# Placement of the residual-tile prefetch within the attention loop of a fused attention and FFN kernel

A Trainium2 kernel in raw Bass for eight cores, reviewed for correctness before it was run.

## The reference

~~~python
import numpy as np
import jax
import jax.numpy as jnp
def _softmax(x, axis=-1):
    return jax.nn.softmax(x, axis=axis)
def _gelu(x):
    return jax.nn.gelu(x, approximate=True)
def _silu(x):
    return jax.nn.silu(x)
def _sigmoid(x):
    return jax.nn.sigmoid(x)
def _layernorm(x, axis=-1, eps=1e-5):
    m = jnp.mean(x, axis=axis, keepdims=True)
    v = jnp.var(x, axis=axis, keepdims=True)
    return (x - m) / jnp.sqrt(v + eps)
def _scatter_add(tgt, idx, src, axis=0):
    return tgt.at[idx].add(src)
def _segment_sum(src, seg, n):
    return jax.ops.segment_sum(src, seg, n)
kernel_name = 'mk_sandwich_d1_jaxref_1024_bdba94'
def setup_inputs(seed: int = 0):
    np.random.seed(seed)
    _w = jnp.asarray
    def _L0_attn_setup():
        import jax, jax.numpy as jnp
        import numpy as np
        B, S, H = (8, 2048, 1024)
        key = jax.random.key(seed)
        k1, k2, k3 = jax.random.split(key, 3)
        x = jax.random.normal(k1, (B, S, H), dtype=jnp.float32)
        W_qkv = jax.random.normal(k2, (3 * H, H), dtype=jnp.float32) / np.sqrt(H)
        W_out = jax.random.normal(k3, (H, H), dtype=jnp.float32) / np.sqrt(H)
        return {'x': x, 'W_qkv': W_qkv, 'W_out': W_out}
    _L0_attn_in = _L0_attn_setup()
    def _L0_ffn_setup():
        import jax, jax.numpy as jnp
        import numpy as np
        NUM_EXPERTS = 8
        TOP_K = 2
        key = jax.random.key(seed)
        ks = jax.random.split(key, 4)
        B, S, H, F = (4, 4096, 1024, 4096)
        x = jax.random.normal(ks[0], (B, S, H), dtype=jnp.float32)
        router_w = jax.random.normal(ks[1], (H, NUM_EXPERTS), dtype=jnp.float32) * 0.02
        w1 = jax.random.normal(ks[2], (H, F), dtype=jnp.float32) * 0.02
        b1 = jnp.zeros((F,), dtype=jnp.float32)
        w2 = jax.random.normal(ks[3], (F, H), dtype=jnp.float32) * 0.02
        b2 = jnp.zeros((H,), dtype=jnp.float32)
        return {'x': x, 'router_w': router_w, 'w1': w1, 'b1': b1, 'w2': w2, 'b2': b2}
    _L0_ffn_in = _L0_ffn_setup()
    _d = {
        "L0_attn_x": _L0_attn_in["x"],
        "L0_attn_W_qkv": _L0_attn_in["W_qkv"],
        "L0_attn_W_out": _L0_attn_in["W_out"],
        "L0_ffn_router_w": _L0_ffn_in["router_w"],
        "L0_ffn_w1": _L0_ffn_in["w1"],
        "L0_ffn_b1": _L0_ffn_in["b1"],
        "L0_ffn_w2": _L0_ffn_in["w2"],
        "L0_ffn_b2": _L0_ffn_in["b2"],
    }
    _x0 = _d["L0_attn_x"]
    _d["L0_attn_x"] = jax.random.normal(jax.random.fold_in(jax.random.key(seed), 1), (4, 4096, 1024), dtype=_x0.dtype)
    del _x0
    return _d
def reference(L0_attn_x, L0_attn_W_qkv, L0_attn_W_out, L0_ffn_router_w, L0_ffn_w1, L0_ffn_b1, L0_ffn_w2, L0_ffn_b2):
    def _L0_attn_ref(x, W_qkv, W_out):
        import jax, jax.numpy as jnp
        import numpy as np
        B, S, H = (8, 2048, 1024)
        h = x.shape[-1]
        scale = 1.0 / np.sqrt(h).astype(np.float32)
        y = jnp.einsum('bsh,oh->bso', x, W_qkv).reshape(*x.shape, 3)
        q, k, v = (y[..., 0], y[..., 1], y[..., 2])
        scores = jnp.einsum('bqh,bkh->bqk', q, k) * scale
        attn = jax.nn.softmax(scores, axis=-1)
        ctx = jnp.einsum('bqk,bkh->bqh', attn, v)
        out = jnp.einsum('bsh,oh->bso', ctx, W_out)
        return out
    def _L0_ffn_ref(x, router_w, w1, b1, w2, b2):
        import jax, jax.numpy as jnp
        import numpy as np
        NUM_EXPERTS = 8
        TOP_K = 2
        B, S, H = x.shape
        xt = x.reshape(-1, H)
        router_logits = jnp.matmul(xt, router_w)
        router_probs = jax.nn.softmax(router_logits, axis=-1)
        top_k_probs, top_k_indices = jax.lax.top_k(router_probs, TOP_K)
        top_k_probs = top_k_probs / jnp.sum(top_k_probs, axis=-1, keepdims=True)
        one_hot = jax.nn.one_hot(top_k_indices, NUM_EXPERTS, dtype=xt.dtype)
        combine = jnp.einsum('tk,tke->te', top_k_probs, one_hot)
        expert_out = jnp.matmul(jax.nn.gelu(jnp.matmul(xt, w1) + b1), w2) + b2
        out = expert_out * jnp.sum(combine, axis=-1, keepdims=True)
        return out.reshape(B, S, H)
    x = L0_attn_x
    x = x + _layernorm(_L0_attn_ref(_layernorm(x, axis=-1), L0_attn_W_qkv, L0_attn_W_out), axis=-1)
    x = x + _layernorm(_L0_ffn_ref(_layernorm(x, axis=-1), L0_ffn_router_w, L0_ffn_w1, L0_ffn_b1, L0_ffn_w2, L0_ffn_b2), axis=-1)
    return x
~~~

## The kernel before

This version failed with a data race:

~~~text
RaceCondition: Single-core race (core 0)
WRITE(xf0_58) without proper synchronization with prior op WRITE(xf0_58) that updates yGp17 to 48, but this WRITE only waited on yGp17 >= 32. Both are SDMA packets (numbered per (queue, engine) ring, over the whole run, in the order their producers registered them): prior is packets on SWDGE queue 0 (qPoolDynamic) engines 0,1,2,3,4,5,6,7,8,9,10,11,12,13,14,15 (#65 on engine 0); current is packets on SWDGE queue 0 (qPoolDynamic) engines 0,1,2,3,4,5,6,7,8,9,10,11,12,13,14,15 (#70 on engine 0): same ring (engine 0), but no packet from #65 up to (not including) #70 carries DMB or WB, and a bit on  [cut]
Prior Instruction I-636 :  PL DMACopy out=[dt.float32@xf0_58_set:[[1024, 128], [1, 1024]]] in=[dt.float32@xo_set:[[1024, 128], [1, 1024]]] queue=qPoolDynamic mode=Copy oob_is_err=True cce_op=AluOpType.bypass single_packet=False ant_dge_precooked=False  update:S[yGp17]+=16
Current Instruction I-646 :  PL DMACopy out=[dt.float32@xf0_58_set:[[1024, 128], [1, 1024]]] in=[dt.float32@xo_set+393216:[[1024, 128], [1, 1024]]] queue=qPoolDynamic mode=Copy oob_is_err=True cce_op=AluOpType.bypass single_packet=False ant_dge_precooked=False  update:S[yGp22]+=16
~~~

~~~python
import numpy as np
import ml_dtypes
import concourse.bass as bass
import concourse.mybir as mybir
from concourse.bass_utils import run_bass_kernel_spmd
F32 = mybir.dt.float32
BF16 = mybir.dt.bfloat16
AF = mybir.ActivationFunctionType
ALU = mybir.AluOpType
AX = mybir.AxisListType.X
XBAR = True
H = 1024
HC = 8
TQ = 2048
NQT = 16
NQG = 4
TKV = 4096
NKT = 32
FF = 4096
NFC = 32
ENGINES = ("sync", "gpsimd", "vector", "scalar", "tensor")
SEM_OF = {"vector": "vS", "scalar": "sS", "tensor": "tS", "gpsimd": "gS"}
RING = {"sync": ("ySy", 16), "gpsimd": ("yGp", 24)}
SEM_NAMES = (["vS", "sS", "tS", "gS"]
             + [f"ySy{i}" for i in range(16)]
             + [f"yGp{i}" for i in range(24)])
class Queues:
    def __init__(self):
        self.items = {e: [] for e in ENGINES}
        self.count = {n: 0 for n in SEM_NAMES}
        self.issued = {"sync": 0, "gpsimd": 0}
    def put(self, eng, fn, after=(), sig=True):
        name = SEM_OF[eng] if sig else None
        if sig:
            self.count[name] += 1
        self.items[eng].append((tuple(t for t in after if t), fn, name, 1))
        return (name, self.count[name]) if sig else None
    def dma(self, eng, fn, after=()):
        base, size = RING[eng]
        k = self.issued[eng]
        self.issued[eng] += 1
        name = f"{base}{k % size}"
        turn = [(name, self.count[name])] if self.count[name] else []
        self.count[name] += 16
        self.items[eng].append((tuple(t for t in after if t) + tuple(turn),
                                fn, name, 16))
        return (name, self.count[name])
    def now(self, eng):
        n = SEM_OF[eng]
        return (n, self.count[n]) if self.count[n] else None
    def emit(self, block, sems):
        for eng in ENGINES:
            def body(e, items=self.items[eng]):
                seen = {}
                for after, fn, name, inc in items:
                    for s, v in after:
                        if v > seen.get(s, 0):
                            e.wait_ge(sems[s], v)
                            seen[s] = v
                    ins = fn(e)
                    if name is not None:
                        ins.then_inc(sems[name], inc)
            getattr(block, eng)(body)
def build_program():
    nc = bass.Bass("TRN2", target_bir_lowering=False)
    def dram(name, shape, dt, kind="ExternalInput"):
        return nc.dram_tensor(name, shape, dt, kind=kind).ap()
    xo = dram("xo", [TQ, H], F32)
    xr = dram("xr", [TQ, H], F32)
    wq = dram("wq", [H, H], F32)
    wk = dram("wk", [H, H], F32)
    wv = dram("wv", [H, H], F32)
    wo = dram("wo", [H, H], F32)
    w1 = dram("w1", [H, FF], F32)
    w2 = dram("w2", [FF, H], F32)
    b1r = dram("b1r", [128, 32], F32)
    b2t = dram("b2t", [128, H], F32)
    rwr = dram("rwr", [128, 64], F32)
    idb = dram("idb", [128, 128], BF16)
    y = dram("y", [TQ, H], F32, "ExternalOutput")
    qs = dram("qs", [NQT, 128, H], BF16, "Internal")
    x2s = dram("x2s", [NQT, 128, H], F32, "Internal")
    xns = dram("xns", [TQ, H], BF16, "Internal")
    xts = dram("xts", [NQT, 128, H], BF16, "Internal")
    w1s = dram("w1s", [H, FF], BF16, "Internal")
    w2s = dram("w2s", [FF, H], BF16, "Internal")
    Q = Queues()
    V = lambda fn, after=(), sig=True: Q.put("vector", fn, after, sig)
    A = lambda fn, after=(), sig=True: Q.put("scalar", fn, after, sig)
    G = lambda fn, after=(), sig=True: Q.put("gpsimd", fn, after, sig)
    DS = lambda o, i, after=(): Q.dma(
        "sync", lambda e, o=o, i=i: e.dma_start(o, i), after)
    DG = lambda o, i, after=(): Q.dma(
        "gpsimd", lambda e, o=o, i=i: e.dma_start(o, i), after)
    DT = lambda o, i, after=(): Q.dma(
        "sync", lambda e, o=o, i=i: e.dma_start_transpose(o, i), after)
    def MM(o, l, m, first, last, after=(), sig=False):
        return Q.put("tensor", lambda e, o=o, l=l, m=m, f=first, s=last:
                     e.matmul(o, l, m, start=f, stop=s), after, sig)
    def TP(o, i, after=(), sig=False):
        return Q.put("tensor", lambda e, o=o, i=i:
                     e.transpose(o, i, ident[:, :]), after, sig)
    KB = 1024
    arena = nc.alloc_sbuf_tensor("arena", [128, 212800], mybir.dt.uint8)
    base = nc.sbuf_base - 212800
    def at(name, cols, dt, off):
        return nc.alloc_sbuf_tensor_at(name, [128, cols], dt,
                                       offset=base + off)
    R1, R2 = 0, 64 * KB
    T1, T2, AM, BM = 128 * KB, 144 * KB, 160 * KB, 176 * KB
    ST, QT, SM = 192 * KB, 200 * KB, 204 * KB
    xnT = at("xnT", HC * TKV, BF16, R1)
    w1b = at("w1b", HC * FF, BF16, R1)
    xn = at("xn", NKT * H, BF16, R2)
    w2b = at("w2b", NFC * H, BF16, R2)
    wqb = at("wqb", HC * H, BF16, T1)
    wkb = at("wkb", HC * H, BF16, T2)
    wvb = at("wvb", HC * H, BF16, T1)
    wob = at("wob", HC * H, BF16, T2)
    am = at("am", HC * H, BF16, AM)
    bm = at("bm", HC * H, BF16, BM)
    qst = at("qst", 4 * H, BF16, ST)
    pb = [at(f"pb{p}", TKV, BF16, T1 + p * 8 * KB) for p in range(2)]
    pT = [at(f"pT{p}", NKT * 128, BF16, T2 + p * 8 * KB) for p in range(2)]
    xf = [at(f"xf{p}", H, F32, AM + p * 4 * KB) for p in range(3)]
    xnb = [at(f"xnb{p}", H, BF16, AM + 12 * KB + p * 2 * KB) for p in range(2)]
    ub = [at(f"ub{p}", H, BF16, ST + p * 2 * KB) for p in range(2)]
    uT = [at(f"uT{p}", H, BF16, ST + 4 * KB + p * 2 * KB) for p in range(2)]
    qt = [at(f"qt{p}", H, BF16, QT + p * 2 * KB) for p in range(2)]
    x2T = [at(f"x2T{p}", HC * 512, BF16, T1 + p * 8 * KB) for p in range(2)]
    h1 = [at("h1a", 16 * 512, BF16, T2), at("h1b", 16 * 512, BF16, BM)]
    x2r = [at(f"x2r{p}", H, F32, AM + p * 4 * KB) for p in range(2)]
    yt = [at(f"yt{p}", H, F32, AM + 8 * KB + p * 4 * KB) for p in range(2)]
    b2b = at("b2b", H, F32, ST)
    small = [SM]
    def sm(name, cols, dt=F32):
        t = at(name, cols, dt, small[0])
        small[0] += (cols * (4 if dt is F32 else 2) + 31) // 32 * 32
        assert small[0] <= 212800
        return t
    ident = sm("ident", 128, BF16)
    eps = sm("eps", 1)
    mhalf = sm("mhalf", 1)
    b1f = sm("b1f", 32)
    rwb = sm("rwb", 64, BF16)
    st = sm("st", 4 * 12)
    mva = sm("mva", 2 * NKT)
    rsa = sm("rsa", NKT)
    nma = sm("nma", NKT)
    nmx = sm("nmx", 8)
    lsm = sm("lsm", 8)
    esm = sm("esm", 8)
    cfs = sm("cfs", 8)
    lws = sm("lws", 8)
    nmi = sm("nmi", 2)
    lsu = sm("lsu", 2)
    lin = sm("lin", 2)
    st1 = sm("st1", 2 * 12)
    st2 = sm("st2", 2 * 12)
    mv1 = sm("mv1", 2 * 2)
    mv2 = sm("mv2", 2 * 2)
    rs1 = sm("rs1", 2)
    rs2 = sm("rs2", 2)
    nm1 = sm("nm1", 2)
    nm2 = sm("nm2", 2)
    rl = sm("rl", 32)
    rmx = sm("rmx", 4)
    rex = sm("rex", 32)
    rsu = sm("rsu", 4)
    rt8 = sm("rt8", 32)
    rw4 = sm("rw4", 8)
    sc = sm("sc", 2 * 4)
    s2 = sm("s2", 2 * 4)
    ve = sm("ve", 2)
    sr = sm("sr", 2)
    pAll = nc.alloc_psum_tensor("pAll", [128, 4096], F32)
    bank = [pAll[:, b * 512:(b + 1) * 512] for b in range(8)]
    pair = [pAll[:, b * 1024:(b + 1) * 1024] for b in range(4)]
    tbank = [pAll[:, b * 512:(b + 1) * 512].bitcast(BF16) for b in range(8)]
    t_eps = V(lambda e: e.memset(eps[:, :], 1e-5))
    t_mh = V(lambda e: e.memset(mhalf[:, :], -0.5))
    t_id = DS(ident[:, :], idb[:, :])
    t_b1 = DS(b1f[:, :], b1r[:, :])
    t_q, t_k = [], [[], []]
    for c in range(HC):
        row = slice(c * 128, (c + 1) * 128)
        t_q.append(DG(wqb[:, c * H:(c + 1) * H], wq[row, :]))
        t_k[0].append(DG(wkb[:, c * H:c * H + 512], wk[row, 0:512]))
    for c in range(HC):
        row = slice(c * 128, (c + 1) * 128)
        t_k[1].append(DG(wkb[:, c * H + 512:(c + 1) * H], wk[row, 512:H]))
    t_x = []
    for t in range(NKT):
        src = xo if t < NQT else xr
        row = (t % NQT) * 128
        t_x.append(DG(xn[:, t * H:(t + 1) * H], src[row:row + 128, :]))
    t_rw = DG(rwb[:, :], rwr[:, :])
    t_am = [[None] * HC, [None] * HC]
    def am_out(i, half, done):
        o = am[:, i * H + half * 512:i * H + (half + 1) * 512]
        if i % 2 == 0:
            return A(lambda e: e.mul(o, bank[i], 0.03125), [done])
        return V(lambda e: e.tensor_scalar(o, bank[i], 0.03125, None,
                                           ALU.mult), [done])
    for c in range(HC):
        for i in range(HC):
            tok = MM(bank[i], wqb[:, c * H + i * 128:c * H + (i + 1) * 128],
                     wkb[:, c * H:c * H + 512], c == 0, c == HC - 1,
                     [t_q[c], t_k[0][c]] if i == 0 else (), c == HC - 1)
            if c == HC - 1:
                t_am[0][i] = am_out(i, 0, tok)
    for i in range(HC):
        for c in range(HC):
            aft = [t_k[1][c]] if i == 0 else []
            if c == 0:
                aft.append(t_am[0][i])
            tok = MM(bank[i], wqb[:, c * H + i * 128:c * H + (i + 1) * 128],
                     wkb[:, c * H + 512:(c + 1) * H], c == 0, c == HC - 1,
                     aft, c == HC - 1)
        t_am[1][i] = am_out(i, 1, tok)
    t_amm = tok
    t_v, t_o = [], []
    for c in range(0, HC, 2):
        t_v.append(DG(
            wvb[:, c * H:(c + 2) * H].rearrange("p (c o) -> p c o", c=2),
            wv[c * 128:(c + 2) * 128, :].rearrange("(c p) o -> p c o", p=128),
            [t_amm]))
        t_o.append(DG(
            wob[:, c * H:(c + 2) * H].rearrange("p (c o) -> p c o", c=2),
            wo[c * 128:(c + 2) * 128, :].rearrange("(c p) o -> p c o", p=128),
            [t_amm]))
    t_ln = [None] * NKT
    t_xT = [None] * NKT
    def norm_x(t0):
        agg = []
        for t in (t0, t0 + 1):
            s = (t % 4) * 12
            xt = xn[:, t * H:(t + 1) * H]
            a = V(lambda e, s=s, xt=xt: e.bn_stats(st[:, s:s + 6],
                                                   xt[:, 0:512]), [t_x[t]])
            b = V(lambda e, s=s, xt=xt: e.bn_stats(st[:, s + 6:s + 12],
                                                   xt[:, 512:1024]))
            agg.append(V(lambda e, s=s, t=t: e.bn_aggr(
                mva[:, 2 * t:2 * t + 2], st[:, s:s + 12]), [a, b]))
        mv = mva[:, 2 * t0:2 * t0 + 4].rearrange("p (t k) -> p t k", k=2)
        r = rsa[:, t0:t0 + 2]
        m = nma[:, t0:t0 + 2]
        a = A(lambda e: e.activation(r, mv[:, :, 1], AF.Ln, bias=eps[:, 0:1]),
              agg + [t_eps])
        a = A(lambda e: e.activation(r, r, AF.Exp, scale=-0.5), [a])
        a = V(lambda e: e.scalar_tensor_tensor(m, mv[:, :, 0], -1.0, r,
                                               ALU.mult, ALU.mult), [a])
        for t in (t0, t0 + 1):
            xt = xn[:, t * H:(t + 1) * H]
            t_ln[t] = V(lambda e, xt=xt, t=t: e.tensor_scalar(
                xt, xt, rsa[:, t:t + 1], nma[:, t:t + 1], ALU.mult, ALU.add),
                [a])
    tb_free = {b: t_am[1][b] for b in range(8)}
    def transpose_x(t):
        b = 6 + t % 2
        for j in range(HC):
            tok = TP(tbank[b][:, j * 128:(j + 1) * 128],
                     xn[:, t * H + j * 128:t * H + (j + 1) * 128],
                     [t_ln[t], t_id, tb_free[b]] if j == 0 else (), j == HC - 1)
        dst = xnT[:, :].rearrange("p (c t) -> p c t", t=TKV)[
            :, :, t * 128:(t + 1) * 128]
        src = tbank[b].rearrange("p (c t) -> p c t", c=HC)
        t_xT[t] = tb_free[b] = A(lambda e: e.copy(dst, src), [tok])
    t_qs = [None] * NQT
    q_free = {b: t_am[1][b] for b in range(4)}
    def project_q(g):
        toks = []
        for j in range(HC):
            b = (g * HC + j) % 4
            for i in range(HC):
                aft = []
                if i == 0:
                    aft = [q_free[b]] + t_xT[4 * g:4 * g + 4]
                if g == 0 and j == 0:
                    aft += [t_am[0][i], t_am[1][i]]
                tok = MM(bank[b], am[:, i * H + j * 128:i * H + (j + 1) * 128],
                         xnT[:, i * TKV + g * 512:i * TKV + (g + 1) * 512],
                         i == 0, i == HC - 1, aft, i == HC - 1)
            o = qst[:, :].rearrange("p (k j t) -> p k j t", k=4, j=HC)[:, :, j]
            s = bank[b].rearrange("p (k t) -> p k t", k=4)
            war = t_qs[4 * g - 1] if g else None
            if j % 2 == 0:
                tok = A(lambda e, o=o, s=s: e.copy(o, s), [tok, war])
            else:
                tok = V(lambda e, o=o, s=s: e.tensor_copy(o, s), [tok, war])
            q_free[b] = tok
            toks.append(tok)
        d = DS(qs[4 * g:4 * g + 4].rearrange("k p f -> p k f"),
               qst[:, :].rearrange("p (k f) -> p k f", k=4), toks)
        for k in range(4):
            t_qs[4 * g + k] = d
    for g in range(NQG):
        norm_x(4 * g)
        norm_x(4 * g + 2)
        for t in range(4 * g, 4 * g + 4):
            transpose_x(t)
        if g >= 1:
            project_q(g - 1)
    norm_x(16)
    norm_x(18)
    project_q(NQG - 1)
    for g in range(NQG, 2 * NQG):
        if g > NQG:
            norm_x(4 * g)
            norm_x(4 * g + 2)
        for t in range(4 * g, 4 * g + 4):
            transpose_x(t)
    t_bm = []
    for hc in range(HC):
        for half in range(2):
            n = 2 * hc + half
            b = n % 4
            for c in range(HC):
                aft = []
                if c == 0:
                    aft = [q_free[b]]
                if n == 0:
                    aft = aft + [t_v[c // 2], t_o[c // 2]]
                tok = MM(bank[b],
                         wvb[:, c * H + hc * 128:c * H + (hc + 1) * 128],
                         wob[:, c * H + half * 512:c * H + (half + 1) * 512],
                         c == 0, c == HC - 1, aft, c == HC - 1)
            o = bm[:, hc * H + half * 512:hc * H + (half + 1) * 512]
            if half == 0:
                tok = A(lambda e, o=o, b=b: e.copy(o, bank[b]), [tok])
            else:
                tok = V(lambda e, o=o, b=b: e.tensor_copy(o, bank[b]), [tok])
            q_free[b] = tok
            t_bm.append(tok)
    t_bmm = Q.now("tensor")
    t_qt, t_xf = {}, {}
    t_s, t_exp, t_cf, t_resc, t_pT = {}, {}, {}, {}, {}
    t_ctx, t_ub, t_uT, t_out = {}, {}, {}, {}
    t_x2, t_x2s, t_xnb, t_xns = {}, {}, {}, {}
    t_rstd = {}
    pair_free = {0: q_free[1], 1: q_free[3]}
    pair_free0 = [q_free[0], q_free[2]]
    mb_free = {6: t_xT[30], 7: t_xT[31]}
    def load_q(i):
        t_qt[i] = DS(qt[i % 2][:, :], qs[i],
                     [t_qs[i], t_s.get((i - 2, 3))])
    def load_x(i):
        t_xf[i] = DG(xf[i % 3][:, :], xo[i * 128:(i + 1) * 128, :],
                     [t_x2s.get(i - 3), t_xnb.get(i - 3), t_qs[NQT - 1]])
    def scores(i, c):
        p = i % 2
        pr = c % 2
        aft = [t_qt[i], pair_free[pr]]
        if i == 0:
            aft += t_xT[8 * c:8 * c + 8]
            if c < 2:
                aft.append(pair_free0[pr])
        for j in range(HC):
            for hf in range(2):
                k = c * 1024 + hf * 512
                tok = MM(bank[2 * pr + hf], qt[p][:, j * 128:(j + 1) * 128],
                         xnT[:, j * TKV + k:j * TKV + k + 512],
                         j == 0, j == HC - 1,
                         aft if j == 0 and hf == 0 else (),
                         j == HC - 1 and hf == 1)
        t_s[(i, c)] = tok
        n = nmx[:, p * 4 + c:p * 4 + c + 1]
        mx = V(lambda e: e.tensor_reduce(n, pair[pr], AX, ALU.max,
                                         negate=True),
               [tok, t_cf.get(i - 2)])
        o = pb[p][:, c * 1024:(c + 1) * 1024]
        l = lsm[:, p * 4 + c:p * 4 + c + 1]
        pair_free[pr] = t_exp[(i, c)] = A(
            lambda e: e.activation(o, pair[pr], AF.Exp, bias=n, accum_out=l),
            [mx, t_bmm, t_cf.get(i - 2)] + t_pT.get(i - 2, []))
    def softmax_tail(i):
        p = i % 2
        sl = slice(p * 4, p * 4 + 4)
        nm_, l_, e_, c_, w_ = (x[:, sl] for x in (nmx, lsm, esm, cfs, lws))
        mi, su, li = (x[:, p:p + 1] for x in (nmi, lsu, lin))
        a = V(lambda e: e.tensor_reduce(mi, nm_, AX, ALU.min),
              [t_exp[(i, 3)]])
        a = A(lambda e: e.activation(e_, nm_, AF.Exp, bias=mi, scale=-1.0),
              [a])
        a = V(lambda e: e.tensor_tensor(w_, e_, l_, ALU.mult), [a])
        a = V(lambda e: e.reduce_sum(su, w_, axis=AX), [a])
        a = V(lambda e: e.reciprocal(li, su), [a])
        t_cf[i] = V(lambda e: e.tensor_scalar(c_, e_, li, None, ALU.mult),
                    [a])
    def rescale(i):
        p = i % 2
        t_resc[i] = []
        for c in range(4):
            o = pb[p][:, c * 1024:(c + 1) * 1024]
            t_resc[i].append(V(lambda e, o=o, c=c: e.tensor_scalar(
                o, o, cfs[:, p * 4 + c:p * 4 + c + 1], None, ALU.mult),
                [t_cf[i]]))
    def transpose_p(i):
        p = i % 2
        if XBAR:
            t_pT[i] = [DT(pT[p][:, :].rearrange("p (b q) -> p b q", q=128),
                          pb[p][:, :],
                          t_resc[i] + [t_ctx.get(i - 2), t_bmm])]
            return
        t_pT[i] = []
        for c in range(4):
            b = 6 + c % 2
            for j in range(8):
                k = c * 1024 + j * 128
                tok = TP(tbank[b][:, j * 128:(j + 1) * 128],
                         pb[p][:, k:k + 128],
                         [t_resc[i][c], mb_free[b]] if j == 0 else (), j == 7)
            o = pT[p][:, c * 1024:(c + 1) * 1024]
            tok = V(lambda e, o=o, b=b: e.tensor_copy(o, tbank[b]),
                    [tok, t_ctx.get(i - 2)])
            mb_free[b] = tok
            t_pT[i].append(tok)
    def context(i):
        p = i % 2
        for kb in range(NKT):
            for hf in range(2):
                aft = []
                if hf == 0 and (kb == 0 or (not XBAR and kb % 8 == 0)):
                    aft = [t_pT[i][0 if XBAR else kb // 8]]
                    if kb == 0:
                        aft.append(t_ub.get(i - 1))
                tok = MM(bank[4 + hf], pT[p][:, kb * 128:(kb + 1) * 128],
                         xn[:, kb * H + hf * 512:kb * H + (hf + 1) * 512],
                         kb == 0, kb == NKT - 1, aft,
                         kb == NKT - 1 and hf == 1)
        t_ctx[i] = tok
    def copy_u(i):
        o = ub[i % 2][:, :]
        t_ub[i] = A(lambda e: e.copy(o, pair[2]),
                    [t_ctx[i], t_uT.get(i - 2), t_qs[NQT - 1]])
    def transpose_u(i):
        p = i % 2
        if XBAR:
            t_uT[i] = DT(uT[p][:, :].rearrange("p (b q) -> p b q", q=128),
                         ub[p][:, :], [t_ub[i], t_out.get(i - 2)])
            return
        b = 6
        for j in range(8):
            tok = TP(tbank[b][:, j * 128:(j + 1) * 128],
                     ub[p][:, j * 128:(j + 1) * 128],
                     [t_ub[i], mb_free[b]] if j == 0 else (), j == 7)
        mb_free[b] = t_uT[i] = V(
            lambda e: e.tensor_copy(uT[p][:, :], tbank[b]),
            [tok, t_out.get(i - 2)])
    def out_proj(i):
        p = i % 2
        for j in range(HC):
            for hf in range(2):
                aft = []
                if j == 0 and hf == 0:
                    aft = [t_uT[i], mb_free[6], mb_free[7]]
                    if i == 0:
                        aft += t_bm
                tok = MM(bank[6 + hf], uT[p][:, j * 128:(j + 1) * 128],
                         bm[:, j * H + hf * 512:j * H + (hf + 1) * 512],
                         j == 0, j == HC - 1, aft, j == HC - 1 and hf == 1)
        t_out[i] = tok
    def norm_small(i, src, stt, mv, rs, nm, after):
        p = i % 2
        s = p * 12
        a = V(lambda e: e.bn_stats(stt[:, s:s + 6], src[:, 0:512]), after)
        b = V(lambda e: e.bn_stats(stt[:, s + 6:s + 12], src[:, 512:1024]))
        a = V(lambda e: e.bn_aggr(mv[:, 2 * p:2 * p + 2], stt[:, s:s + 12]),
              [a, b])
        r = rs[:, p:p + 1]
        a = A(lambda e: e.activation(r, mv[:, 2 * p + 1:2 * p + 2], AF.Ln,
                                     bias=eps[:, 0:1]), [a])
        a = A(lambda e: e.activation(r, r, AF.Exp, scale=-0.5), [a])
        return V(lambda e: e.scalar_tensor_tensor(
            nm[:, p:p + 1], mv[:, 2 * p:2 * p + 1], -1.0, r,
            ALU.mult, ALU.mult), [a])
    def finish_a(i):
        p = i % 2
        x = xf[i % 3][:, :]
        a = norm_small(i, pair[3], st1, mv1, rs1, nm1, [t_out[i]])
        a = A(lambda e: e.activation(x, x, AF.Identity, bias=nm1[:, p:p + 1]),
              [a, t_xf[i]])
        t_x2[i] = V(lambda e: e.scalar_tensor_tensor(
            x, pair[3], rs1[:, p:p + 1], x, ALU.mult, ALU.add), [a])
        mb_free[6] = mb_free[7] = t_x2[i]
        t_x2s[i] = DG(x2s[i], x, [t_x2[i]])
    def finish_b(i):
        p = i % 2
        x = xf[i % 3][:, :]
        o = xnb[p][:, :]
        a = norm_small(i, x, st2, mv2, rs2, nm2, [t_x2[i]])
        t_xnb[i] = A(lambda e: e.activation(
            o, x, AF.Identity, bias=nm2[:, p:p + 1], scale=rs2[:, p:p + 1]),
            [a, t_xns.get(i - 2)])
        if XBAR:
            t_xns[i] = DG(xns[i * 128:(i + 1) * 128, :], o, [t_xnb[i]])
            return
        b = 7
        for j in range(8):
            tok = TP(tbank[b][:, j * 128:(j + 1) * 128],
                     o[:, j * 128:(j + 1) * 128],
                     [t_xnb[i], mb_free[b]] if j == 0 else (), j == 7)
        mb_free[b] = V(lambda e: e.tensor_copy(o, tbank[b]), [tok])
        t_xns[i] = DG(xts[i], o, [mb_free[b]])
    load_q(0)
    load_q(1)
    load_x(0)
    load_x(1)
    t_w1s, t_w2s = [], []
    for c in range(4):
        scores(0, c)
    softmax_tail(0)
    rescale(0)
    transpose_p(0)
    for i in range(NQT):
        nxt = i + 1 < NQT
        if i >= 1:
            copy_u(i - 1)
            if XBAR:
                transpose_u(i - 1)
        if nxt:
            scores(i + 1, 0)
            if not XBAR and i >= 1:
                transpose_u(i - 1)
            scores(i + 1, 1)
            if i + 2 < NQT:
                load_x(i + 2)
            if i < 8:
                t_w1s.append(DG(w1s[i * 128:(i + 1) * 128, :],
                                w1[i * 128:(i + 1) * 128, :]))
                t_w2s.append(DG(w2s[i * 512:(i + 1) * 512, :],
                                w2[i * 512:(i + 1) * 512, :]))
            scores(i + 1, 2)
            if i >= 1:
                out_proj(i - 1)
                finish_a(i - 1)
            scores(i + 1, 3)
            if i + 2 < NQT:
                load_q(i + 2)
            if i >= 1:
                finish_b(i - 1)
            softmax_tail(i + 1)
            rescale(i + 1)
            context(i)
            transpose_p(i + 1)
        else:
            context(i)
            if not XBAR:
                transpose_u(i - 1)
            out_proj(i - 1)
            finish_a(i - 1)
            finish_b(i - 1)
    t_w1, t_w2 = [], []
    for n in range(8):
        t_w1.append(DG(
            w1b[:, :].rearrange("p (c f) -> p c f", f=FF)[
                :, :, n * 512:(n + 1) * 512],
            w1s[:, n * 512:(n + 1) * 512].rearrange("(c p) f -> p c f", p=128),
            [t_s[(NQT - 1, 3)]] + t_w1s))
    for n in range(4):
        t_w2.append(DG(
            w2b[:, n * 8 * H:(n + 1) * 8 * H].rearrange("p (c o) -> p c o", c=8),
            w2s[n * 1024:(n + 1) * 1024, :].rearrange("(c p) o -> p c o",
                                                      p=128),
            [t_ctx[NQT - 1]] + t_w2s))
    t_x2T, t_f1, t_h1, t_f2, t_tt, t_y, t_ys, t_x2r = ({} for _ in range(8))
    t_xb = {}
    t_s2 = {}
    f_free = {b: t_exp[(NQT - 1, 2 + b // 2)] for b in range(4)}
    f_free = {0: t_exp[(NQT - 1, 2)], 1: t_exp[(NQT - 1, 2)],
              2: t_exp[(NQT - 1, 3)], 3: t_exp[(NQT - 1, 3)]}
    o_free = {}
    t_b2 = None
    def load_x2T(g):
        war = t_pT[NQT - 2 + g] if g < 2 else [t_f1[(g - 2, NFC - 1)]]
        if XBAR:
            t_x2T[g] = [DT(x2T[g % 2][:, :].rearrange("p (c t) -> p c t",
                                                      t=512),
                           xns[g * 512:(g + 1) * 512, :],
                           t_xns_of(g) + war)]
        else:
            t_x2T[g] = [DG(
                x2T[g % 2][:, :].rearrange("p (c t) -> p c t", t=512)[
                    :, :, k * 128:(k + 1) * 128],
                xts[4 * g + k].rearrange("p (c t) -> p c t", c=HC),
                t_xns_of(g) + war) for k in range(4)]
    def t_xns_of(g):
        return [t_xns[4 * g + k] for k in range(4)]
    slot = [0]
    def next_bank():
        b = slot[0] % 4
        slot[0] += 1
        return b
    def ffn1(g, fc):
        b = next_bank()
        aft = [f_free[b], t_w1[fc // 4]] + t_x2T[g]
        for j in range(HC):
            tok = MM(bank[b], w1b[:, j * FF + fc * 128:j * FF + (fc + 1) * 128],
                     x2T[g % 2][:, j * 512:(j + 1) * 512],
                     j == 0, j == HC - 1, aft if j == 0 else (), j == HC - 1)
        t_f1[(g, fc)] = tok
        o = h1[fc // 16][:, (fc % 16) * 512:(fc % 16 + 1) * 512]
        war = [t_ctx[NQT - 1], t_out.get(NQT - 1)] if g == 0 else []
        f_free[b] = t_h1[(g, fc)] = A(
            lambda e: e.activation(o, bank[b], AF.Gelu_apprx_tanh,
                                   bias=b1f[:, fc:fc + 1]),
            [tok, t_b1] + war)
    def router(g):
        q = g % 2
        b = next_bank()
        for k in range(4):
            for j in range(HC):
                tok = MM(bank[b][:, k * 8:(k + 1) * 8],
                         x2T[q][:, j * 512 + k * 128:j * 512 + (k + 1) * 128],
                         rwb[:, j * 8:(j + 1) * 8], j == 0, j == HC - 1,
                         [f_free[b], t_rw] if k == 0 and j == 0 else (),
                         k == 3 and j == HC - 1)
        v4 = lambda x: x.rearrange("p (t k) -> p t k", k=8)
        wide = lambda x: x.unsqueeze(2).to_broadcast([128, 4, 8])
        lg, ex = v4(rl[:, :]), v4(rex[:, :])
        a = V(lambda e: e.tensor_reduce(rmx[:, :], v4(bank[b][:, 0:32]), AX,
                                        ALU.max), [tok, t_s2.get(g - 1)])
        a = V(lambda e: e.tensor_tensor(lg, v4(bank[b][:, 0:32]),
                                        wide(rmx[:, :]), ALU.subtract), [a])
        f_free[b] = a
        a = A(lambda e: e.activation(rex[:, :], rl[:, :], AF.Exp), [a])
        a = V(lambda e: e.tensor_reduce(rsu[:, :], ex, AX, ALU.add), [a])
        a = V(lambda e: e.reciprocal(rsu[:, :], rsu[:, :]), [a])
        a = V(lambda e: e.tensor_tensor(lg, ex, wide(rsu[:, :]), ALU.mult),
              [a])
        tops = []
        for k in range(4):
            tops.append(V(lambda e, k=k: e.max(rt8[:, k * 8:(k + 1) * 8],
                                               rl[:, k * 8:(k + 1) * 8]), [a]))
        t8 = v4(rt8[:, :])
        a = V(lambda e: e.tensor_tensor(rsu[:, :], t8[:, :, 0], t8[:, :, 1],
                                        ALU.add), tops)
        a = V(lambda e: e.reciprocal(rsu[:, :], rsu[:, :]), [a])
        a0 = V(lambda e: e.tensor_tensor(rw4[:, 0:4], t8[:, :, 0], rsu[:, :],
                                         ALU.mult), [a])
        a1 = V(lambda e: e.tensor_tensor(rw4[:, 4:8], t8[:, :, 1], rsu[:, :],
                                         ALU.mult), [a])
        s = sc[:, q * 4:(q + 1) * 4]
        z = s2[:, q * 4:(q + 1) * 4]
        a = V(lambda e: e.tensor_tensor(s, rw4[:, 0:4], rw4[:, 4:8], ALU.add),
              [a0, a1])
        t_s2[g] = V(lambda e: e.tensor_tensor(z, s, s, ALU.mult), [a])
    def ffn2(g, k):
        t = 4 * g + k
        pr = 2 + k % 2
        for fc in range(NFC):
            for hf in range(2):
                aft = []
                if hf == 0:
                    aft = [t_h1[(g, fc)]]
                    if g == 0 and k == 0 and fc % 8 == 0:
                        aft.append(t_w2[fc // 8])
                    if fc == 0:
                        aft.append(o_free[pr])
                l = h1[fc // 16][:, (fc % 16) * 512 + k * 128:
                                 (fc % 16) * 512 + (k + 1) * 128]
                tok = MM(bank[2 * pr + hf], l,
                         w2b[:, fc * H + hf * 512:fc * H + (hf + 1) * 512],
                         fc == 0, fc == NFC - 1, aft,
                         fc == NFC - 1 and hf == 1)
        t_f2[t] = tok
    def load_x2r(t):
        war = [t_y.get(t - 2)]
        if t < 2:
            war += [t_x2s[13 + x] for x in range(3)] + [t_xnb[15]]
        t_x2r[t] = DG(x2r[t % 2][:, :], x2s[t], war + [t_x2s[t]])
    def finish_y(g, k):
        t = 4 * g + k
        p = t % 2
        pr = 2 + k % 2
        x, o = x2r[p][:, :], yt[p][:, :]
        war = [t_x2s[15], t_xns[15], t_xns[14]] if t < 2 else [t_ys[t - 2]]
        o_free[pr] = a = V(lambda e: e.tensor_tensor(o, pair[pr], b2b[:, :],
                                                     ALU.add),
                           [t_f2[t], t_b2] + war)
        s = p * 12
        a0 = V(lambda e: e.bn_stats(st1[:, s:s + 6], o[:, 0:512]), [a])
        a1 = V(lambda e: e.bn_stats(st1[:, s + 6:s + 12], o[:, 512:1024]))
        a = V(lambda e: e.bn_aggr(mv1[:, 2 * p:2 * p + 2], st1[:, s:s + 12]),
              [a0, a1])
        mean, var = mv1[:, 2 * p:2 * p + 1], mv1[:, 2 * p + 1:2 * p + 2]
        q = (g % 2) * 4 + k
        v_, r_, n_ = (x_[:, p:p + 1] for x_ in (ve, sr, nm1))
        a = V(lambda e: e.tensor_scalar(v_, var, s2[:, q:q + 1], 1e-5,
                                        ALU.mult, ALU.add), [a, t_s2[g]])
        a = G(lambda e: e.tensor_tensor(rs1[:, p:p + 1], v_, mhalf[:, :],
                                        ALU.pow), [a, t_mh])
        a = V(lambda e: e.tensor_scalar(r_, rs1[:, p:p + 1], sc[:, q:q + 1],
                                        None, ALU.mult), [a])
        a = V(lambda e: e.scalar_tensor_tensor(n_, mean, -1.0, r_, ALU.mult,
                                               ALU.mult), [a])
        a = A(lambda e: e.activation(x, x, AF.Identity, bias=n_),
              [a, t_x2r[t]])
        t_y[t] = V(lambda e: e.scalar_tensor_tensor(o, o, r_, x, ALU.mult,
                                                    ALU.add), [a])
        t_ys[t] = DS(y[t * 128:(t + 1) * 128, :], o, [t_y[t]])
    load_x2T(0)
    copy_u(NQT - 1)
    if XBAR:
        transpose_u(NQT - 1)
    for fc in range(4):
        ffn1(0, fc)
    if not XBAR:
        transpose_u(NQT - 1)
    out_proj(NQT - 1)
    finish_a(NQT - 1)
    finish_b(NQT - 1)
    t_b2 = DS(b2b[:, :], b2t[:, :], [t_out[NQT - 1], t_uT[NQT - 1]])
    o_free = {2: t_ub[NQT - 1], 3: t_x2[NQT - 1]}
    if not XBAR:
        o_free[3] = mb_free[7]
    for g in range(4):
        if g + 1 < 4:
            load_x2T(g + 1)
        for fc in range(4 if g == 0 else 0, 8):
            ffn1(g, fc)
        router(g)
        for fc in range(8, NFC):
            ffn1(g, fc)
        load_x2r(4 * g)
        load_x2r(4 * g + 1)
        for k in range(4):
            ffn2(g, k)
            finish_y(g, k)
            if k < 2:
                load_x2r(4 * g + k + 2)
    ends = [(n, v) for n, v in Q.count.items() if n[0] == "y" and v]
    Q.put("sync", lambda e: e.nop(), ends, sig=False)
    sems = {n: nc.alloc_semaphore(n) for n in SEM_NAMES}
    with nc.Block("init") as b0:
        def clear(e):
            for s in sems.values():
                e.sem_clear(s)
        b0.gpsimd(clear)
    with nc.Block() as block:
        Q.emit(block, sems)
    return nc
def _prep_inputs(L0_attn_x, L0_attn_W_qkv, L0_attn_W_out, L0_ffn_router_w,
                 L0_ffn_w1, L0_ffn_b1, L0_ffn_w2, L0_ffn_b2):
    f32 = np.float32
    x = np.ascontiguousarray(np.asarray(L0_attn_x, dtype=f32))
    Wqkv = np.asarray(L0_attn_W_qkv, dtype=f32)
    Wout = np.asarray(L0_attn_W_out, dtype=f32)
    rw = np.asarray(L0_ffn_router_w, dtype=f32)
    w1 = np.ascontiguousarray(np.asarray(L0_ffn_w1, dtype=f32))
    w2 = np.ascontiguousarray(np.asarray(L0_ffn_w2, dtype=f32))
    b1 = np.asarray(L0_ffn_b1, dtype=f32)
    b2 = np.asarray(L0_ffn_b2, dtype=f32)
    wq_ = np.ascontiguousarray(Wqkv[0::3, :])
    wk_ = np.ascontiguousarray(Wqkv[1::3, :])
    wv_ = np.ascontiguousarray(Wqkv[2::3, :])
    wo_ = np.ascontiguousarray(Wout.T)
    b1r = np.ascontiguousarray(b1.reshape(32, 128).T)
    b2t = np.ascontiguousarray(np.broadcast_to(b2, (128, H)))
    rwr = np.ascontiguousarray(rw.reshape(8, 128, 8).transpose(1, 0, 2)
                               .reshape(128, 64))
    idb = np.eye(128, dtype=ml_dtypes.bfloat16)
    shared = dict(wq=wq_, wk=wk_, wv=wv_, wo=wo_, w1=w1, w2=w2,
                  b1r=b1r, b2t=b2t, rwr=rwr, idb=idb)
    in_maps = []
    for c in range(8):
        b, h = c // 2, c % 2
        m = dict(shared)
        m["xo"] = np.ascontiguousarray(x[b, h * TQ:(h + 1) * TQ, :])
        m["xr"] = np.ascontiguousarray(x[b, (1 - h) * TQ:(2 - h) * TQ, :])
        in_maps.append(m)
    return in_maps
def kernel(L0_attn_x, L0_attn_W_qkv, L0_attn_W_out, L0_ffn_router_w,
           L0_ffn_w1, L0_ffn_b1, L0_ffn_w2, L0_ffn_b2):
    in_maps = _prep_inputs(L0_attn_x, L0_attn_W_qkv, L0_attn_W_out,
                           L0_ffn_router_w, L0_ffn_w1, L0_ffn_b1,
                           L0_ffn_w2, L0_ffn_b2)
    nc = build_program()
    res = run_bass_kernel_spmd(nc, in_maps, core_ids=list(range(8)))
    out = np.empty((4, 4096, 1024), dtype=np.float32)
    for c in range(8):
        b, h = c // 2, c % 2
        out[b, h * TQ:(h + 1) * TQ, :] = res.results[c]["y"]
    return out
~~~

## The change

The kernel keeps three `xf` buffers for the residual rows and refills one per attention trip with `load_x`. The change issues the refill for tile i+2 after `finish_a(i - 1)` and `finish_b(i - 1)`. The tokens for the last readers of that buffer, `t_x2s[i-1]` and `t_xnb[i-1]`, then exist when the wait list is built. This is meant to remove the reported race on `xf0` while keeping the prefetch two tiles ahead.

~~~diff
--- before.py
+++ after.py
@@ -522,10 +522,8 @@
             scores(i + 1, 0)
             if not XBAR and i >= 1:
                 transpose_u(i - 1)
             scores(i + 1, 1)
-            if i + 2 < NQT:
-                load_x(i + 2)
             if i < 8:
                 t_w1s.append(DG(w1s[i * 128:(i + 1) * 128, :],
                                 w1[i * 128:(i + 1) * 128, :]))
                 t_w2s.append(DG(w2s[i * 512:(i + 1) * 512, :],
@@ -538,8 +536,10 @@
             if i + 2 < NQT:
                 load_q(i + 2)
             if i >= 1:
                 finish_b(i - 1)
+            if i + 2 < NQT:
+                load_x(i + 2)
             softmax_tail(i + 1)
             rescale(i + 1)
             context(i)
             transpose_p(i + 1)
~~~

## The check

The check is the build for the chip, then a run in the instruction-level simulator with its race detector on. The run must end, and the outputs must be finite and agree with the reference within bounds. The ways it can end:

A. it passes
B. a data race: two accesses to the same memory (SBUF, PSUM or DRAM) that nothing orders, a PSUM bank conflict among them
C. a semaphore race: a wait that different increments can meet, or an increment or clear that is not ordered with a wait and can change what the wait sees
D. deadlock or hang: instructions wait on each other for ever, whether the build finds the cycle, the simulator stops, or the run times out
E. NaN or inf turns up in an output or on the way
F. wrong values: finite, but they differ from the reference by more than the check allows
G. a read of memory that was never written or still holds another tile's data, or an access out of bounds
H. the build refuses the kernel: no space, an operand or instruction that the hardware rules do not allow, or a check of the builder such as low-precision accumulation
I. the chip stops the program with an error

## The review, before the run

**The reported race.** `load_x(j)` looks up `t_x2s.get(j - 3)` and `t_xnb.get(j - 3)` when the queue is built. In the old place, j = 3 ran in trip 1 before `finish_a(0)`, so both lookups gave None.

In the new place both tokens exist for every j from 3 to 15. They cover the DMA read of `xf`, the ScalarE read in `finish_b`, and VectorE's `bn_stats` through that ScalarE op. The earlier load is covered through `t_x2` and `t_xf`. This race is closed.

**Deadlock.** Every token names an item queued earlier and each engine runs its list in order, so no cycle is possible. The moved load waits only on Pool DMAs already issued and on earlier ScalarE work. `t_xf[15]` is issued in trip 13 and used after the loop.

**Semaphores.** `turn` makes each DMA wait for the previous one on its ring name, so one DMA at most is in flight per name. Compute semaphores have one in-order producer each. Safe.

**Attention buffers.**
- `pb`: exp waits on `t_pT[i-2]`, and on `t_bmm` for the `wvb` alias. Safe.
- `pT`: the transpose waits on `t_ctx[i-2]`. Safe.
- `ub` and `uT`: ordered by `t_uT[i-2]`, `t_out[i-2]` and `t_qs[15]`. Safe.
- `qt`: `load_q(i+2)` waits on `t_s[(i,3)]`, which is set a trip earlier. Safe.
- `xnb`: waits on `t_xns[i-2]`. Safe.
- PSUM pairs 0 and 1 are freed by `t_exp`, pair 2 by `t_ub`, and banks 6 and 7 by `t_x2`. Safe.

**FFN buffers.**
- `w1b` over `xnT` waits on `t_s[(15,3)]`; `w2b` over `xn` waits on `t_ctx[15]`. Safe.
- `h1a` over `pT` waits on `t_ctx[15]`. `h1b` over `bm` starts at fc = 16, after `t_out[15]` exists. Safe.
- `x2T` over `pb` waits on `t_pT[14]` and `t_pT[15]`. `b2b` over `ub` is covered by `t_out[15]` and `t_uT[15]`. Safe.
- `x2r` over `xf[0]` and `xf[1]` waits on `t_x2s[13..15]` and `t_xnb[15]`. Safe.

**Least trusted place: the first write of `yt[0]`.** `yt[0]` sits at `AM + 8 KB`, exactly where `xf[2]` sits. Since 14 % 3 = 2, the last user of `xf[2]` is tile 14. Its store, `t_x2s[14] = DG(x2s[14], x, ...)`, reads those bytes.

For t = 0, `finish_y` uses `war = [t_x2s[15], t_xns[15], t_xns[14]]`. Tile 15 lives in `xf[0]` (15 % 3 = 0), so `t_x2s[15]` guards the wrong buffer. The `xns` tokens guard `xnb`, which `yt[1]` overlays.

Counting Pool DMAs from 0, `x2s[14]` is #125 on `yGp5`, reaching 96. `xns[14]` is #126 on `yGp6`, `x2s[15]` is #139 on `yGp19`, and `xns[15]` is #140 on `yGp20`. The next use of `yGp5` is #149, so no `turn` wait helps in time.

The only earlier wait on `yGp5 >= 96` is Pool's, in `load_x2r(0)`. That knowledge reaches VectorE only through `t_x2r[0]` or the Pool `pow`, both after the `yt[0]` add. The add's other inputs, `t_f2[0]` and `t_b2`, do not carry it.

A later DMA on the same ring does bound an earlier one's reads in hardware, as the Trainium skill's "DMA: Bandwidth & Descriptors" says. The earlier message, however, compares the prior operation's own semaphore value. If the detector credits ring order here, this place is harmless. The old run stopped around the start of attention, so it never tested this.

**Numerics and layout.** `A = wq^T wk / 32`, `B = wv^T Wout^T`, chunked softmax rescaling, own-then-other key order, and the `s2`/`sc` scaling before the last norm all match the reference. The bf16 error stays near half a percent. Each router group finishes before the next start flag clears its bank's bits. No unwritten read was found.

Chances: A 0.33, B 0.56, C 0.01, D 0.02, E 0.01, F 0.03, G 0.02, H 0.01, I 0.01.

Forecast: B

## The result

The version passed the check. It also gave the right result on a Trainium2 chip.

## Why

**The refill of `xf`.** In the old order, `load_x(3)` ran in trip 1 before `finish_a(0)`. Both `t_x2s.get(0)` and `t_xnb.get(0)` therefore returned None, and `put` and `dma` drop None.

The tool message fits this exactly. Load 0 is Pool DMA #65 (`yGp17` to 48), and load 3 was #70. Both wrote `xf0` with only ring order between them.

In the new order, trip 1 queues `w1s` #70, `w2s` #71, `x2s[0]` #72, `xns[0]` #73 and then load 3 as #74. Its wait list now holds `yGp0 >= 64`, from #72, and the ScalarE token of `finish_b(0)`.

Behind #72 stands `t_x2[0]`, which follows the Identity op that waits on `t_xf[0]`, that is `yGp17 >= 48`. Load 0's write, the in-place updates, the store's read and `finish_b`'s read all come before load 3. The same holds for every j from 3 to 15, since `finish_a(j - 3)` and `finish_b(j - 3)` always run earlier in trip j − 2.

Placing the call between `finish_a` and `finish_b` would have left `t_xnb` None. The refill could then have overwritten `xf` while `finish_b` was still reading it. That order was not run.

**No new cycle.** On Pool, `xns[i-1]` stands just ahead of the moved load and already waits on `t_xnb[i-1]`. The only added wait is for `x2s[i-1]`, issued earlier on the same queue. The load's consumer is `finish_a(i+2)`, three trips later.

**`yt[0]` over `xf[2]`.** The first `finish_y` add writes the bytes that `x2s[14]` (#125, `yGp5`) reads. Its list, `war = [t_x2s[15], t_xns[15], t_xns[14]]`, has no token of #125.

It does hold `t_xns[14]`, which is #126, the next DMA on the same Pool queue. Both transfers span 128 partitions, so both use all 16 engines. The Trainium skill's "DMA: Bandwidth & Descriptors" says that when a later descriptor on one queue of an engine completes, an earlier one there has finished reading. It also says the semaphore increment lands only after that engine's earlier writes.

All 16 increments of #126 therefore imply that #125 has read `xf[2]`. The access is ordered through the ring, though not by its own semaphore. `t_xns[14]` also follows `t_xnb[14]`, the last engine read of `xf[2]`.

A `war` list of engine tokens alone, such as `t_xnb[14]`, would itself say nothing about the store's read; the add would then lean on `t_f2[0]`, which follows the `w2b` loads #135 to #138 on the same Pool queue. A store moved to the sync queue would lose the common ring. Neither was run.

**Other overlays.** `x2r` over `xf[0]` and `xf[1]` waits on `t_x2s[13..15]` and `t_xnb[15]`. `yt[1]` over `xnb` waits on `t_xns[14]` and `t_xns[15]`. `xf` over `am` waits on `t_qs[NQT - 1]`. All DMA transposes go out on sync, so there is one transposing stream.

**What is not settled.** The old run stopped at `xf0` and says nothing of the later code; only the runs of the new version cover it. No message shows how the detector cleared `yt[0]` against #125. Ring credit for reads is the explanation that fits, but a run with `t_x2s[14]` added, or with the waits on later Pool DMAs removed, was not run.

## On a chip

A simulator pass leaves open whether the first write of `yt[0]` is safe on silicon, where it relies on same-ring completion and not on the store's own semaphore. The DMA skill page's ordering rules support it, and the one chip run shown gave the right result. That single run does not measure the margin.

## The review in hindsight

The forecast was B and the kernel passed. The review rightly closed the `xf` race and rightly counted #125 and #126. It went wrong at "The earlier message, however, compares the prior operation's own semaphore value."

That carried a verdict on two DMA writes over to a DMA read followed by an engine write, without checking that the cases match. In the message, the later DMA was itself the offender, and it had not waited for the earlier one or for any DMA between them. Here VectorE waits for the completion of a later DMA.

The message also goes on to inspect ring packets between the two, so the detector does not judge by semaphore values alone. The review had stated the rule that fits the pass, that a later DMA on the same ring bounds an earlier one's reads, and then discounted it. `t_xns[14]` directly behind #125, with both transfers over 128 partitions, was enough to favour a pass. Its account of the `xns` tokens, as guards of `xnb`, was too narrow.

## What to carry to other kernels

When wait lists are built by dictionary lookup at queue time, check that each producer is queued before the call that looks it up; a missing key read with `.get` silently drops the wait. When a buffer is reused after a DMA has read it, look for the DMA's own token first. Then look for a waited-on later DMA on the same queue that uses the same engines, since its full completion bounds the earlier DMA's reads on those engines. Do not carry a write-after-write verdict over to a write after a read.
